# Raw-semaphore transformer layer: layernorm, 16-head causal attention with three-part bf16 scores, and a top-1 low-rank expert branch

A Trainium2 kernel in raw Bass, reviewed for correctness before it was run.

## The reference

~~~python
import numpy as np
import jax
import jax.numpy as jnp
def _softmax(x, axis=-1):
    return jax.nn.softmax(x, axis=axis)
def _gelu(x):
    return jax.nn.gelu(x, approximate=True)
def _silu(x):
    return jax.nn.silu(x)
def _sigmoid(x):
    return jax.nn.sigmoid(x)
def _layernorm(x, axis=-1, eps=1e-05):
    m = jnp.mean(x, axis=axis, keepdims=True)
    v = jnp.var(x, axis=axis, keepdims=True)
    return (x - m) / jnp.sqrt(v + eps)
def _scatter_add(tgt, idx, src, axis=0):
    return tgt.at[idx].add(src)
def _segment_sum(src, seg, n):
    return jax.ops.segment_sum(src, seg, n)
kernel_name = 'mk_prb_d1_jaxref_r8_7d2753'
def setup_inputs(seed: int=0):
    np.random.seed(seed)
    _w = jnp.asarray
    def _L0_attn_setup():
        import jax, jax.numpy as jnp
        import numpy as np
        N_HEADS = 16
        key = jax.random.key(seed)
        ks = jax.random.split(key, 9)
        B, S, D = (2, 256, 256)
        s = 0.02
        return {'X': jax.random.normal(ks[0], (B, S, D), jnp.float32), 'Wq': jax.random.normal(ks[1], (D, D), jnp.float32) * s, 'bq': jax.random.normal(ks[2], (D,), jnp.float32) * s, 'Wk': jax.random.normal(ks[3], (D, D), jnp.float32) * s, 'bk': jax.random.normal(ks[4], (D,), jnp.float32) * s, 'Wv': jax.random.normal(ks[5], (D, D), jnp.float32) * s, 'bv': jax.random.normal(ks[6], (D,), jnp.float32) * s, 'Wo': jax.random.normal(ks[7], (D, D), jnp.float32) * s, 'bo': jax.random.normal(ks[8], (D,), jnp.float32) * s}
    _L0_attn_in = _L0_attn_setup()
    def _L0_ffn_setup():
        import jax, jax.numpy as jnp
        import numpy as np
        RANK = 64
        SCALING = 1.0 / RANK
        TEMPERATURE = 1.0
        key = jax.random.key(seed)
        k_x, k_a, k_b, k_w = jax.random.split(key, 4)
        B_, S, D = (4, 256, 256)
        E, R, O = (8, RANK, 256)
        x = jax.random.normal(k_x, (B_, S, D), dtype=jnp.float32)
        A = jax.random.normal(k_a, (E, R, D), dtype=jnp.float32) * (1.0 / np.sqrt(D))
        Bw = jax.random.normal(k_b, (E, O, R), dtype=jnp.float32) * 0.02
        Wr = jax.random.normal(k_w, (E, D), dtype=jnp.float32) * (1.0 / np.sqrt(D))
        br = jnp.zeros((E,), dtype=jnp.float32)
        return {'x': x, 'A': A, 'B': Bw, 'Wr': Wr, 'br': br}
    _L0_ffn_in = _L0_ffn_setup()
    _d = {'L0_attn_X': _L0_attn_in['X'], 'L0_attn_Wq': _L0_attn_in['Wq'], 'L0_attn_bq': _L0_attn_in['bq'], 'L0_attn_Wk': _L0_attn_in['Wk'], 'L0_attn_bk': _L0_attn_in['bk'], 'L0_attn_Wv': _L0_attn_in['Wv'], 'L0_attn_bv': _L0_attn_in['bv'], 'L0_attn_Wo': _L0_attn_in['Wo'], 'L0_attn_bo': _L0_attn_in['bo'], 'L0_ffn_A': _L0_ffn_in['A'], 'L0_ffn_B': _L0_ffn_in['B'], 'L0_ffn_Wr': _L0_ffn_in['Wr'], 'L0_ffn_br': _L0_ffn_in['br']}
    _x0 = _d['L0_attn_X']
    _d['L0_attn_X'] = jax.random.normal(jax.random.fold_in(jax.random.key(seed), 1), (1, 1024, 256), dtype=_x0.dtype)
    del _x0
    return _d
def reference(L0_attn_X, L0_attn_Wq, L0_attn_bq, L0_attn_Wk, L0_attn_bk, L0_attn_Wv, L0_attn_bv, L0_attn_Wo, L0_attn_bo, L0_ffn_A, L0_ffn_B, L0_ffn_Wr, L0_ffn_br):
    def _L0_attn_ref(X, Wq, bq, Wk, bk, Wv, bv, Wo, bo):
        import jax, jax.numpy as jnp
        import numpy as np
        N_HEADS = 16
        B, S, D = X.shape
        H = N_HEADS
        d_head = D // H
        scale = jnp.asarray(1.0 / np.sqrt(np.sqrt(d_head)), X.dtype)
        Q = (X @ Wq.T + bq).reshape(B, S, H, d_head) * scale
        K = (X @ Wk.T + bk).reshape(B, S, H, d_head) * scale
        V = (X @ Wv.T + bv).reshape(B, S, H, d_head)
        scores = jnp.einsum('bqhd,bkhd->bhqk', Q, K)
        causal = jnp.tril(jnp.ones((S, S), bool))
        scores = jnp.where(causal[None, None], scores, -jnp.inf)
        attn = jax.nn.softmax(scores.astype(jnp.float32), axis=-1).astype(X.dtype)
        out = jnp.einsum('bhqk,bkhd->bqhd', attn, V).reshape(B, S, D)
        return out @ Wo.T + bo
    def _L0_ffn_ref(x, A, B, Wr, br):
        import jax, jax.numpy as jnp
        import numpy as np
        RANK = 64
        SCALING = 1.0 / RANK
        TEMPERATURE = 1.0
        batch, seq, d = x.shape
        E, out_dim = (B.shape[0], B.shape[1])
        x_flat = x.reshape(-1, d)
        logits = (x_flat @ Wr.T + br) / TEMPERATURE
        probs = jax.nn.softmax(logits, axis=-1)
        expert_idx = jnp.argmax(probs, axis=-1)
        expert_weight = jnp.max(probs, axis=-1)
        h = jnp.einsum('nd,erd->ner', x_flat, A)
        y = jnp.einsum('ner,eor->neo', h, B) * SCALING
        sel = jnp.take_along_axis(y, expert_idx[:, None, None], axis=1)[:, 0, :]
        out_flat = sel * expert_weight[:, None]
        return out_flat.reshape(batch, seq, out_dim)
    x = L0_attn_X
    xn = _layernorm(x, axis=-1)
    x = x + _L0_attn_ref(xn, L0_attn_Wq, L0_attn_bq, L0_attn_Wk, L0_attn_bk, L0_attn_Wv, L0_attn_bv, L0_attn_Wo, L0_attn_bo) + _L0_ffn_ref(xn, L0_ffn_A, L0_ffn_B, L0_ffn_Wr, L0_ffn_br)
    return x
_drawn_inputs = setup_inputs
def setup_inputs(seed=0):
    import zlib
    import numpy as np
    out = dict(_drawn_inputs(seed))
    spreads = {'L0_ffn_br': (0.0, 2.0)}
    factors = {'L0_attn_Wq': 8.0,
     'L0_attn_bq': 8.0,
     'L0_attn_Wk': 8.0,
     'L0_attn_bk': 64.0,
     'L0_attn_Wv': 6.465,
     'L0_attn_bv': 8.0,
     'L0_attn_Wo': 5.095,
     'L0_attn_bo': 7.977,
     'L0_ffn_A': 8.0,
     'L0_ffn_B': 8.0,
     'L0_ffn_Wr': 8.0}
    for name, (base, spread) in spreads.items():
        noise = np.random.default_rng([zlib.crc32(name.encode()), seed]).standard_normal(out[name].shape)
        drawn = base * np.exp(spread * noise) if base else spread * noise
        out[name] = jnp.asarray(drawn.astype(out[name].dtype))
    for name, factor in factors.items():
        out[name] = (out[name] * factor).astype(out[name].dtype)
    return out
~~~

## The kernel

A first version; none has passed the check yet.

The kernel computes the whole layer on five engines with hand-written semaphores. It makes Q and K in fp32, cuts each into three bf16 parts and stacks six products per head dimension, so that a bf16 matmul gives near-fp32 scores. A separate score pass finds each query's causal maximum, which is appended to the query stack as two bf16 rows. Exponentials then need no further shift, and a ones column in `v_aug` yields the denominators. The expert branch masks all experts' hidden rows with a one-hot choice and runs in the PSUM banks that later hold the scores.

~~~python
from contextlib import ExitStack
import concourse.bass as bass
from concourse import mybir
F32 = mybir.dt.float32
BF16 = mybir.dt.bfloat16
ALU = mybir.AluOpType
ACT = mybir.ActivationFunctionType
AX = mybir.AxisListType
P = 128
LOW = -3.0e38
EPS = 1e-5
def layer_kernel(nc, X, Wq, bq, Wk, bk, Wv, bv, Wo, bo, A, B, Wr, br, out):
    _, S, D = X.shape
    E, R, _ = A.shape
    H = 16
    DH = D // H
    SCALE = DH ** -0.25
    T = S // P
    C = D // P
    ER = E * R
    ERC = ER // P
    HALF = S // 2
    HB = HALF // P
    G = 4
    PARTS = 6
    KR = PARTS * DH
    MR = KR + 2
    VW = 32
    NP = 3
    LAG = 2
    units = [(0, 0), (0, 1), (1, 1), (2, 1), (3, 1), (1, 0), (2, 0), (3, 0)]
    NU = len(units)
    steps = [(u, kb) for u, (g, j) in enumerate(units) for kb in range(HB * (j + 1))]
    NS = len(steps)
    first_step = [min(s for s in range(NS) if steps[s][0] == u) for u in range(NU)]
    last_step = [max(s for s in range(NS) if steps[s][0] == u) for u in range(NU)]
    diagonal = [kb >= HB * units[u][1] for u, kb in steps]
    hidden_before = [sum(diagonal[:s]) for s in range(NS + 1)]
    mx_tiles = []
    for u, (g, j) in enumerate(units):
        for qb in range(HB * j, HB * j + HB):
            for h in range(G):
                if j:
                    mx_tiles.append((u, qb, h, 0, HALF))
                mx_tiles.append((u, qb, h, HALF * j, P * (qb - HB * j + 1)))
    mx_end = [max(i for i, t in enumerate(mx_tiles) if t[0] == u) + 1 for u in range(NU)]
    DUE = 3
    PRE = 44
    def mx_by(s):
        for u in range(1, NU):
            due = first_step[u] - DUE
            if s < due:
                s0 = first_step[u - 1] - DUE if u > 1 else -1
                n0 = mx_end[u - 1] if u > 1 else PRE
                return n0 + (mx_end[u] - n0) * (s - s0) // (due - s0)
        return mx_end[-1]
    fills = [("wk", 0), ("wq", 0), ("x", 0), ("x", 1), ("kq", 0), ("kq", 1), ("x", 2), ("x", 3),
             ("kq", 2), ("kq", 3), ("wr", 0), ("lg", 0), ("wv", 0)] \
        + [("at", c) for c in range(C)] + [("kq", i) for i in range(4, 8)] \
        + [("v", i) for i in range(T // 2)] + [("bt", i) for i in range(2)] + [("wo", 0)]
    NB = 4
    for t in range(T + 2):
        if t < T:
            fills.append(("h", t))
        if 1 <= t <= T:
            fills.append(("ht", t - 1))
        if t >= 2:
            fills.append(("y", t - 2))
    reader = {"wk": "act", "wq": "act", "x": "act", "kq": "act", "wr": "act", "lg": "dve", "wv": "act",
              "at": "act", "v": "dve", "bt": "act", "wo": "act", "h": "dve", "ht": "act", "y": "dve"}
    def read_by(i):
        who = reader[fills[i][0]]
        return who, sum(reader[f[0]] == who for f in fills[:i + 1])
    at_fill = {f: i for i, f in enumerate(fills)}
    pe_jobs = []
    done = 0
    n_h = at_fill[("h", 0)]
    for i, f in enumerate(fills):
        pe_jobs.append(("fill", (f,)))
        share = PRE * (i + 1 - n_h) // (len(fills) - n_h)
        while i >= n_h and done < share:
            pe_jobs.append(("mx", (done,)))
            done += 1
        if f == ("y", 4):
            assert done >= mx_end[0]
            pe_jobs.append(("m", (0,)))
    END = NS + 8
    turn_at = {last_step[u] + 3: u for u in range(NU)}
    m_at = {first_step[u] - DUE + 1: u for u in range(1, NU)}
    hT_at, out_at = {}, {}
    for n, u in enumerate((4, NU - 1)):
        tail = 0 if u == NU - 1 else 1
        for i in range(2):
            hT_at.setdefault(last_step[u] + 3 + tail * (1 + i), []).append(2 * n + i)
            out_at.setdefault(last_step[u] + 3 + tail * (3 + i), []).append(2 * n + i)
    for s in range(END):
        if s < NS:
            pe_jobs.append(("st", (s,)))
        while done < mx_by(s):
            pe_jobs.append(("mx", (done,)))
            done += 1
        if s in m_at:
            pe_jobs.append(("m", (m_at[s],)))
        if LAG <= s < NS + LAG:
            pe_jobs.append(("pv", (s - LAG,)))
        if s in turn_at:
            pe_jobs.append(("turn", (turn_at[s],)))
        for n in hT_at.get(s, []):
            pe_jobs.append(("hT", (n,)))
        for n in out_at.get(s, []):
            pe_jobs.append(("out", (n,)))
    assert done == len(mx_tiles)
    misc_uses = [(w, k[0]) for w, k in pe_jobs if w in ("m", "turn", "hT") or (w == "out" and k[0] < 2)]
    dve_jobs = []
    for w, k in pe_jobs:
        if w == "fill":
            what, i = k[0]
            if what == "kq":
                dve_jobs.append(("cut", (i,)))
            elif what == "lg":
                dve_jobs.append(("lg", ()))
            elif what in ("v", "h", "y"):
                dve_jobs.append((what, (i,)))
            if k[0] == ("kq", 5):
                dve_jobs.append(("choice", ()))
        elif w in ("mx", "out"):
            dve_jobs.append((w, k))
        elif w == "turn":
            dve_jobs.append(("norm", k))
    act_jobs = {}
    for at, u in m_at.items():
        act_jobs.setdefault(at + 1, []).append(("m", u))
    for u in range(NU):
        act_jobs.setdefault(last_step[u] + 3, []).append(("acc", u))
    for at, ns in hT_at.items():
        act_jobs.setdefault(at + 1, []).extend(("hT", n) for n in ns)
    kq_items = [(w, c, j) for c in range(C) for j in range(2) for w in ("k", "q")]
    with ExitStack() as ctx:
        def sb(name, shape, dt=F32):
            return ctx.enter_context(nc.sbuf_tensor(name, shape, dt))
        def sem(name):
            return ctx.enter_context(nc.semaphore(name))
        x_sb = sb("x_sb", [P, T, D])
        xn_sb = sb("xn_sb", [P, T, D])
        xnT = sb("xnT", [P, C, S])
        w_raw = {n: sb(f"{n}_raw", [P, C, D]) for n in ("wk", "wq", "wv", "wo")}
        w_T = {n: sb(f"{n}_T", [P, C, D]) for n in ("wk", "wq", "wv", "wo")}
        a_raw = sb("a_raw", [P, ERC, D])
        a_T = sb("a_T", [P, C, ER])
        b_raw = sb("b_raw", [P, C, E, R])
        b_T = sb("b_T", [P, ERC, D])
        wr_raw = sb("wr_raw", [E, D])
        wr_T = sb("wr_T", [P, C, E])
        bias_k = sb("bias_k", [P, C])
        bias_q = sb("bias_q", [P, C])
        half_bias = {"k": sb("half_bk", [P, C]), "q": sb("half_bq", [P, C])}
        bv_all = sb("bv_all", [P, D])
        bo_all = sb("bo_all", [P, D])
        br_all = sb("br_all", [P, E])
        ident = sb("ident", [P, P])
        ident_bf = sb("ident_bf", [P, P], BF16)
        causal = sb("causal", [P, HALF])
        prio = sb("prio", [P, E])
        stats = sb("stats", [P, T, 6])
        mv = sb("mv", [P, T, 2])
        veps = sb("veps", [P, T])
        std = sb("std", [P, T])
        rstd = sb("rstd", [P, T])
        nmr = sb("nmr", [P, T])
        full = sb("full", [P, 2, HALF])
        rest = sb("rest", [P, 2, HALF])
        NPT = 4
        parts = sb("parts", [P, NPT, 3, HALF], BF16)
        stack = {"k": sb("k_stack", [P, H, S], BF16), "q": sb("q_stack", [P, H, S], BF16)}
        v_aug = sb("v_aug", [P, T, H, VW])
        prob = sb("prob", [P, NP, G, HALF])
        heads = xn_sb
        hm = sb("hm", [P, 2, ER])
        hmT = sb("hmT", [P, 2, ERC, P])
        acc_sb = hm
        headsT = hmT[:].rearrange("p b q n -> p b (q n)")
        masked = sb("masked", [P, 2, HALF], BF16)
        pm = sb("pm", [P, 2, 2, G, HB])
        mpart = sb("mpart", [P, 2, HB, 2, G], BF16)
        mrow = sb("mrow", [2 * G, 2, HALF], BF16)
        rsum = sb("rsum", [P, HB, G])
        lg = sb("lg", [P, T, E])
        ex = sb("ex", [P, T, E])
        cand = sb("cand", [P, T, E])
        onehot = sb("onehot", [P, T, E])
        r1 = sb("r1", [P, T])
        r2 = sb("r2", [P, T])
        r3 = sb("r3", [P, T])
        wgt = sb("wgt", [P, T])
        bank = [ctx.enter_context(nc.psum_tensor(f"bank{i}", [P, 512], F32)) for i in range(4)]
        mx_bank = bank[0:2]
        acc_bank = bank[2]
        misc = bank[3]
        def out_bank(n):
            return misc if n < 2 else mx_bank[n - 2]
        st = [ctx.enter_context(nc.psum_tensor(f"st{i}", [P, 2, 512], F32)) for i in range(2)]
        fill_bank = [st[0][:, 0, :], st[0][:, 1, :], st[1][:, 0, :], st[1][:, 1, :]]
        scratch = nc.dram_tensor("stack_scratch", (2 * C * 2, H // C, DH, PARTS, HALF), BF16, kind="Internal").ap()
        l_x = [sem(f"l_x{j}") for j in range(2)]
        l_w = {n: sem(f"l_{n}") for n in ("wk", "wq", "wv", "wo", "a", "b", "wr")}
        l_bkq = sem("l_bkq")
        l_bv = sem("l_bv")
        l_bo = sem("l_bo")
        l_br = sem("l_br")
        s_ident0 = sem("s_ident0")
        s_ident = sem("s_ident")
        s_const0 = sem("s_const0")
        s_causal = sem("s_causal")
        s_prio = sem("s_prio")
        s_vone = sem("s_vone")
        s_kone = sem("s_kone")
        s_veps = sem("s_veps")
        s_std = sem("s_std")
        s_nmr = sem("s_nmr")
        s_xn = sem("s_xn")
        s_bias = sem("s_bias")
        s_xb = sem("s_xb")
        filled = sem("filled")
        read_act = sem("read_act")
        read_dve = sem("read_dve")
        freed = {"act": read_act, "dve": read_dve}
        s_part1 = sem("s_part1")
        s_parts = sem("s_parts")
        s_scr = [sem(f"s_scr{i}") for i in range(8)]
        s_stack = [sem(f"s_stack{i}") for i in range(8)]
        s_lm = sem("s_lm")
        s_ex = sem("s_ex")
        dve_chain = sem("dve_chain")
        mx_ready = sem("mx_ready")
        mx_taken = sem("mx_taken")
        m_split = sem("m_split")
        m_turned = sem("m_turned")
        m_row = sem("m_row")
        m_there = [sem(f"m_there{u}") for u in range(NU)]
        st_ready = sem("st_ready")
        exp_done = sem("exp_done")
        hidden = sem("hidden")
        pv_done = sem("pv_done")
        acc_taken = sem("acc_taken")
        acc_turned = sem("acc_turned")
        heads_there = sem("heads_there")
        hT_ready = sem("hT_ready")
        hT_taken = sem("hT_taken")
        o_ready = sem("o_ready")
        o_there = sem("o_there")
        s_out = sem("s_out")
        block = ctx.enter_context(nc.Block())
        xin = X.rearrange("b (t p) c -> p (b t) c", p=P)
        xout = out.rearrange("b (t p) c -> p (b t) c", p=P)
        @block.sync
        def _(sp):
            sp.dma_start(x_sb[:, 0:HB, :], xin[:, 0:HB, :]).then_inc(l_x[0], 16)
            for n, w in (("wk", Wk), ("wq", Wq)):
                sp.dma_start(w_raw[n][:], w.rearrange("(a p) c -> p a c", p=P)).then_inc(l_w[n], 16)
            sp.dma_start(bias_k[:], bk.rearrange("(a p) -> p a", p=P), allow_slow_non_contiguous=True).then_inc(l_bkq, 16)
            sp.dma_start(bias_q[:], bq.rearrange("(a p) -> p a", p=P), allow_slow_non_contiguous=True).then_inc(l_bkq, 16)
            sp.dma_start(x_sb[:, HB:T, :], xin[:, HB:T, :]).then_inc(l_x[1], 16)
            sp.dma_start(wr_raw[:], Wr).then_inc(l_w["wr"], 16)
            sp.dma_start(br_all[:], br.partition_broadcast(P)).then_inc(l_br, 16)
            sp.dma_start(w_raw["wv"][:], Wv.rearrange("(a p) c -> p a c", p=P)).then_inc(l_w["wv"], 16)
            sp.dma_start(a_raw[:], A.rearrange("e r c -> (e r) c").rearrange("(a p) c -> p a c", p=P))\
              .then_inc(l_w["a"], 16)
            sp.dma_start(bv_all[:], bv.partition_broadcast(P)).then_inc(l_bv, 16)
            sp.dma_start(bo_all[:], bo.partition_broadcast(P)).then_inc(l_bo, 16)
            for a in range(C):
                sp.dma_start(b_raw[:, a], B[:, a * P:(a + 1) * P, :].rearrange("e p r -> p e r"))\
                  .then_inc(l_w["b"], 16)
            sp.dma_start(w_raw["wo"][:], Wo.rearrange("(a p) c -> p a c", p=P)).then_inc(l_w["wo"], 16)
            for i, (w, c, j) in enumerate(kq_items):
                sp.wait_ge(s_parts, i + 1)
                to = scratch[i].rearrange("h d s n -> (h d) s n")
                src = parts[:, i % NPT]
                runs = ((0, 0, 3), (3, 0, 2), (5, 0, 1)) if w == "q" else None
                if w == "q":
                    for s0, p0, n in runs:
                        sp.dma_start(to[:, s0:s0 + n, :], src[:, p0:p0 + n, :]).then_inc(s_scr[i], 16)
                else:
                    for s0, p0, n in ((0, 0, 3), (3, 1, 2), (5, 2, 1)):
                        sp.dma_start(to[:, s0:s0 + n, :],
                                     src[:, p0:p0 + 1, :].broadcast_to([P, n, HALF]))\
                          .then_inc(s_scr[i], 16)
                sp.wait_ge(s_scr[i], 48)
                sp.dma_start(stack[w][0:KR, c * 8:c * 8 + 8, j * HALF:(j + 1) * HALF],
                             scratch[i].rearrange("h d s n -> (d s) h n")).then_inc(s_stack[i], 16)
            for u, (g, j) in enumerate(units):
                sp.wait_ge(m_row, u + 1)
                for k in range(2):
                    sp.dma_start(stack["q"][KR + k:KR + k + 1, g * G:g * G + G, j * HALF:(j + 1) * HALF],
                                 mrow[k * G:(k + 1) * G, u % 2, :]).then_inc(m_there[u], 16)
            for n in range(4):
                sp.wait_ge(o_there, n + 1)
                t = (1 - n // 2) * HB + 2 * (n % 2)
                sp.dma_start(xout[:, t:t + 2, :], x_sb[:, t:t + 2, :]).then_inc(s_out, 16)
            sp.wait_ge(s_out, 16 * T // 2)
        @block.gpsimd
        def _(pool):
            nc.gpsimd.memset(ident[:], 0.0).then_inc(s_ident0, 1)
            pool.wait_ge(s_ident0, 1)
            nc.gpsimd.affine_select(out=ident[:], in_=ident[:], compare_op=ALU.not_equal, fill=1.0, base=0,
                                    pattern=[[-1, P]], channel_multiplier=1).then_inc(s_ident, 1)
            nc.gpsimd.memset(causal[:], 0.0).then_inc(s_const0, 1)
            pool.wait_ge(s_ident, 1)
            nc.gpsimd.tensor_copy(ident_bf[:], ident[:]).then_inc(s_ident, 1)
            pool.wait_ge(s_const0, 1)
            nc.gpsimd.affine_select(out=causal[:], in_=causal[:], compare_op=ALU.is_ge, fill=LOW,
                                    base=HALF - P, pattern=[[-1, HALF]], channel_multiplier=1)\
              .then_inc(s_causal, 1)
            for e in range(E):
                last = nc.gpsimd.memset(prio[:, e:e + 1], float(E - e))
            last.then_inc(s_prio, 1)
            nc.gpsimd.memset(v_aug[:, :, :, DH:VW], 0.0).then_inc(s_vone, 1)
            pool.wait_ge(s_vone, 1)
            nc.gpsimd.memset(v_aug[:, :, :, DH:DH + 1], 1.0).then_inc(s_vone, 1)
            pool.wait_ge(l_bo, 16)
            pool.wait_ge(s_xn, T)
            for t in range(T):
                last = nc.gpsimd.tensor_tensor(x_sb[:, t, :], x_sb[:, t, :], bo_all[:], ALU.add)
                last.then_inc(s_xb, 1)
            pool.wait_ge(s_xb, T)
            nc.gpsimd.memset(stack["k"][KR:MR, :, :], 1.0).then_inc(s_kone, 1)
            pool.wait_ge(s_kone, 1)
            for s, (u, kb) in enumerate(steps):
                if diagonal[s]:
                    pool.wait_ge(exp_done, 2 * s + 2)
                    seen = prob[:, s % NP, :, 0:P]
                    nc.gpsimd.affine_select(out=seen, in_=seen, compare_op=ALU.is_ge, fill=0.0, base=0,
                                            pattern=[[0, G], [1, P]], channel_multiplier=-1)\
                      .then_inc(hidden, 1)
        @block.scalar
        def _(act):
            def take(f):
                act.wait_ge(filled, at_fill[f] + 1)
                return fill_bank[at_fill[f] % NB]
            def copy_fill(f, dst):
                nc.scalar.copy(dst, take(f)[:, 0:dst.free_size()]).then_inc(read_act, 1)
            def std_of(j):
                act.wait_ge(s_veps, j + 1)
                nc.scalar.activation(std[:, j * HB:(j + 1) * HB], veps[:, j * HB:(j + 1) * HB], ACT.Sqrt)\
                  .then_inc(s_std, 1)
            def keys_queries(i):
                w, c, j = kq_items[i]
                src = take(("kq", i))
                if i >= 2:
                    act.wait_ge(s_parts, i - 1)
                if i >= NPT:
                    act.wait_ge(s_scr[i - NPT], 48)
                nc.scalar.activation(full[:, i % 2, :], src, ACT.Identity, bias=half_bias[w][:, c:c + 1],
                                     scale=SCALE)
                nc.scalar.activation(parts[:, i % NPT, 0, :], src, ACT.Identity,
                                     bias=half_bias[w][:, c:c + 1], scale=SCALE).then_inc(read_act, 1)
            def maximum_rows(u):
                act.wait_ge(m_turned, u + 1)
                if u >= 2:
                    act.wait_ge(m_there[u - 2], 32)
                nc.scalar.copy(mrow[:, u % 2, :], misc[0:2 * G, 0:HALF // 2].bitcast(BF16)).then_inc(m_row, 1)
            std_of(0)
            for f in fills:
                what, i = f
                if f == ("x", 2):
                    std_of(1)
                if f == ("kq", 0):
                    act.wait_ge(s_bias, 1)
                if reader[what] != "act":
                    continue
                if what in ("wk", "wq", "wv", "wo"):
                    copy_fill(f, w_T[what][:].rearrange("p c n -> p (c n)"))
                elif what == "x":
                    c, j = i % 2, i // 2
                    copy_fill(f, xnT[:, c, j * HALF:(j + 1) * HALF])
                elif what == "kq":
                    keys_queries(i)
                elif what == "wr":
                    copy_fill(f, wr_T[:].rearrange("p c n -> p (c n)"))
                elif what == "at":
                    copy_fill(f, a_T[:, i, :])
                elif what == "bt":
                    copy_fill(f, b_T[:, 2 * i:2 * i + 2, :].rearrange("p c n -> p (c n)"))
                elif what == "ht":
                    if i >= 2:
                        act.wait_ge(filled, at_fill[("y", i - 2)] + 1)
                    copy_fill(f, hmT[:, i % 2].rearrange("p c n -> p (c n)"))
                if f == ("wv", 0):
                    act.wait_ge(s_lm, 1)
                    nc.scalar.activation(ex[:], lg[:], ACT.Exp).then_inc(s_ex, 1)
                if f == ("ht", 4):
                    maximum_rows(0)
            def accumulators(u):
                act.wait_ge(pv_done, last_step[u] + 1)
                if u >= 2:
                    act.wait_ge(acc_turned, u - 1)
                nc.scalar.copy(acc_sb[:, u % 2, :], acc_bank[:]).then_inc(acc_taken, 1)
            def heads_turned(n):
                act.wait_ge(hT_ready, n + 1)
                if n >= C:
                    act.wait_ge(o_ready, C)
                nc.scalar.copy(headsT[:, n % C, :], misc[:]).then_inc(hT_taken, 1)
            for s in range(END + 2):
                for what, k in act_jobs.get(s, []):
                    {"m": maximum_rows, "acc": accumulators, "hT": heads_turned}[what](k)
                if s < NS:
                    u, kb = steps[s]
                    w = HALF - P * max(0, kb - HB * units[u][1])
                    for hp in range(2):
                        act.wait_ge(st_ready, 2 * s + hp + 1)
                        if s >= NP:
                            act.wait_ge(pv_done, s - NP + 1)
                        nc.scalar.activation(prob[:, s % NP, 2 * hp:2 * hp + 2, 0:w], st[hp][:, :, 0:w], ACT.Exp)\
                          .then_inc(exp_done, 1)
        @block.vector
        def _(dve):
            chain = [0]
            def link(ins):
                chain[0] += 1
                ins.then_inc(dve_chain, 1)
                dve.wait_ge(dve_chain, chain[0])
            def take(f):
                dve.wait_ge(filled, at_fill[f] + 1)
                return fill_bank[at_fill[f] % NB]
            for j in range(2):
                dve.wait_ge(l_x[j], 16)
                ts = range(j * HB, (j + 1) * HB)
                r = slice(j * HB, (j + 1) * HB)
                for t in ts:
                    last = nc.vector.bn_stats(stats[:, t, :], x_sb[:, t, :])
                link(last)
                for t in ts:
                    last = nc.vector.bn_aggr(mv[:, t, :], stats[:, t, :])
                link(last)
                nc.vector.tensor_scalar_add(veps[:, r], mv[:, r, 1], EPS).then_inc(s_veps, 1)
                dve.wait_ge(s_std, j + 1)
                link(nc.vector.reciprocal(rstd[:, r], std[:, r]))
                link(nc.vector.scalar_tensor_tensor(nmr[:, r], mv[:, r, 0], -1.0, rstd[:, r], ALU.mult, ALU.mult))
                for t in ts:
                    nc.vector.tensor_scalar(xn_sb[:, t, :], x_sb[:, t, :], rstd[:, t:t + 1], nmr[:, t:t + 1],
                                            ALU.mult, ALU.add).then_inc(s_xn, 1)
                if j == 0:
                    dve.wait_ge(l_bkq, 32)
                    nc.vector.tensor_scalar_mul(half_bias["k"][:], bias_k[:], SCALE)
                    nc.vector.tensor_scalar_mul(half_bias["q"][:], bias_q[:], SCALE).then_inc(s_bias, 1)
            def cut(i):
                slot = parts[:, i % NPT]
                dve.wait_ge(read_act, read_by(at_fill[("kq", i)])[1])
                link(nc.vector.tensor_tensor(rest[:, i % 2, :], full[:, i % 2, :], slot[:, 0, :], ALU.subtract))
                link(nc.vector.tensor_copy(slot[:, 1, :], rest[:, i % 2, :]))
                nc.vector.tensor_tensor(slot[:, 2, :], rest[:, i % 2, :], slot[:, 1, :], ALU.subtract)\
                  .then_inc(s_parts, 1)
            def router_logits():
                src = take(("lg", 0))[:, 0:T * E].rearrange("p (t e) -> p t e", e=E)
                dve.wait_ge(l_br, 16)
                nc.vector.tensor_tensor(lg[:], src, br_all[:].unsqueeze(1).broadcast_to([P, T, E]), ALU.add)\
                  .then_inc(read_dve, 1)
                dve.wait_ge(read_dve, read_by(at_fill[("lg", 0)])[1])
                link(nc.vector.reduce_max(r1[:], lg[:], AX.X))
                nc.vector.tensor_tensor(lg[:], lg[:], r1[:].unsqueeze(2).broadcast_to([P, T, E]), ALU.subtract)\
                  .then_inc(s_lm, 1)
            def router_choice():
                dve.wait_ge(s_ex, 1)
                dve.wait_ge(s_prio, 1)
                def each(r):
                    return r[:].unsqueeze(2).broadcast_to([P, T, E])
                link(nc.vector.reduce_sum(r1[:], ex[:], AX.X))
                link(nc.vector.reciprocal(r2[:], r1[:]))
                link(nc.vector.tensor_tensor(ex[:], ex[:], each(r2), ALU.mult))
                link(nc.vector.reduce_max(r3[:], ex[:], AX.X))
                nc.vector.tensor_scalar_mul(wgt[:], r3[:], 1.0 / R)
                link(nc.vector.tensor_tensor(cand[:], ex[:], each(r3), ALU.is_equal))
                link(nc.vector.tensor_tensor(cand[:], cand[:], prio[:].unsqueeze(1).broadcast_to([P, T, E]),
                                             ALU.mult))
                link(nc.vector.reduce_max(r1[:], cand[:], AX.X))
                link(nc.vector.tensor_tensor(onehot[:], cand[:], each(r1), ALU.is_equal))
            def values(i):
                src = take(("v", i)).rearrange("p (t h d) -> p t h d", t=2, d=DH)
                if i == 0:
                    dve.wait_ge(l_bv, 16)
                nc.vector.tensor_tensor(
                    v_aug[:, 2 * i:2 * i + 2, :, 0:DH], src,
                    bv_all[:].rearrange("p (h d) -> p h d", d=DH).unsqueeze(1).broadcast_to([P, 2, H, DH]),
                    ALU.add).then_inc(read_dve, 1)
            def chosen_rows(t):
                src = take(("h", t)).rearrange("p (e r) -> p e r", e=E)
                if t >= 2:
                    dve.wait_ge(filled, at_fill[("ht", t - 2)] + 1)
                nc.vector.tensor_tensor(hm[:, t % 2, :].rearrange("p (e r) -> p e r", e=E), src,
                                        onehot[:, t, :].unsqueeze(2).broadcast_to([P, E, R]), ALU.mult)\
                  .then_inc(read_dve, 1)
            def expert_out(t):
                src = take(("y", t))[:, 0:D]
                dve.wait_ge(s_xb, t + 1)
                nc.vector.scalar_tensor_tensor(x_sb[:, t, :], src, wgt[:, t:t + 1], x_sb[:, t, :], ALU.mult, ALU.add)\
                  .then_inc(read_dve, 1)
            def maximum(i):
                u, qb, h, k0, w = mx_tiles[i]
                j = units[u][1]
                dve.wait_ge(mx_ready, i + 1)
                src = mx_bank[i % 2]
                b = qb - HB * j
                if j and k0 == 0:
                    nc.vector.reduce_max(pm[:, u % 2, 0, h, b:b + 1], src[:, 0:w], AX.X).then_inc(mx_taken, 1)
                else:
                    nc.vector.tensor_tensor_reduce(
                        out=masked[:, i % 2, 0:w], in0=src[:, 0:w], in1=causal[:, HALF - w:HALF], scale=1.0, scalar=LOW,
                        op0=ALU.add, op1=ALU.max, accum_out=pm[:, u % 2, 1, h, b:b + 1]).then_inc(mx_taken, 1)
                if i + 1 == mx_end[u]:
                    dve.wait_ge(mx_taken, i + 1)
                    m = pm[:, u % 2, 1]
                    if j:
                        link(nc.vector.tensor_tensor(m, pm[:, u % 2, 0], m, ALU.max))
                    if u >= 2:
                        dve.wait_ge(m_turned, u - 1)
                    part = [mpart[:, u % 2, :, k, :].rearrange("p b h -> p h b") for k in range(2)]
                    link(nc.vector.tensor_scalar_mul(part[0], m, -1.0))
                    nc.vector.scalar_tensor_tensor(part[1], m, -1.0, part[0],
                                                   ALU.mult, ALU.subtract).then_inc(m_split, 1)
            def normalise(u):
                g, j = units[u]
                dve.wait_ge(acc_turned, u + 1)
                src = misc[:].rearrange("p (b h w) -> p b h w", b=HB, h=G)
                link(nc.vector.reciprocal(rsum[:], src[:, :, :, DH]))
                nc.vector.tensor_tensor(
                    heads[:, j * HB:(j + 1) * HB, g * G * DH:(g + 1) * G * DH].rearrange("p b (h d) -> p b h d", h=G),
                    src[:, :, :, 0:DH], rsum[:].unsqueeze(3).broadcast_to([P, HB, G, DH]), ALU.mult)\
                  .then_inc(heads_there, 1)
            def result(n):
                j = 1 - n // 2
                t = j * HB + 2 * (n % 2)
                dve.wait_ge(o_ready, n + 1)
                rows = x_sb[:, t:t + 2, :]
                nc.vector.tensor_tensor(rows, out_bank(n)[:].rearrange("p (t c) -> p t c", t=2), rows, ALU.add)\
                  .then_inc(o_there, 1)
            for what, k in dve_jobs:
                {"cut": cut, "lg": router_logits, "choice": router_choice, "v": values, "h": chosen_rows,
                 "y": expert_out, "mx": maximum, "norm": normalise, "out": result}[what](*k)
        @block.tensor
        def _(pe):
            def fill(f):
                i = at_fill[f]
                if i >= NB:
                    who, n = read_by(i - NB)
                    pe.wait_ge(freed[who], n)
                return fill_bank[i % NB]
            def turn(f, pairs):
                dst = fill(f)
                for k, (src, n) in enumerate(pairs):
                    last = nc.tensor.transpose(dst[:, k * n:k * n + n], src, ident[0:n, 0:n])
                last.then_inc(filled, 1)
            def read(f):
                who, n = read_by(at_fill[f])
                pe.wait_ge(freed[who], n)
            def do_fill(f):
                what, i = f
                if what in ("wk", "wq", "wv", "wo"):
                    pe.wait_ge(l_w[what], 16)
                    if f == fills[0]:
                        pe.wait_ge(s_ident, 1)
                    turn(f, [(w_raw[what][:, a, c * P:(c + 1) * P], P) for c in range(C) for a in range(C)])
                elif what == "x":
                    c, j = i % 2, i // 2
                    pe.wait_ge(s_xn, (j + 1) * HB)
                    turn(f, [(xn_sb[:, t, c * P:(c + 1) * P], P) for t in range(j * HB, (j + 1) * HB)])
                elif what == "wr":
                    pe.wait_ge(l_w["wr"], 16)
                    turn(f, [(wr_raw[:, c * P:(c + 1) * P], E) for c in range(C)])
                elif what == "at":
                    pe.wait_ge(l_w["a"], 16)
                    turn(f, [(a_raw[:, a, i * P:(i + 1) * P], P) for a in range(ERC)])
                elif what == "bt":
                    pe.wait_ge(l_w["b"], 32)
                    turn(f, [(b_raw[:, a, 2 * q:2 * q + 2, :].rearrange("p e r -> p (e r)"), P)
                             for q in (2 * i, 2 * i + 1) for a in range(C)])
                elif what == "kq":
                    w, c, j = kq_items[i]
                    dst = fill(f)
                    read(("w" + w, 0))
                    read(("x", 2 * j + 1))
                    for k in range(C):
                        last = nc.tensor.matmul(dst, w_T["w" + w][:, k, c * P:(c + 1) * P],
                                                xnT[:, k, j * HALF:(j + 1) * HALF], start=k == 0, stop=k == C - 1)
                    last.then_inc(filled, 1)
                elif what == "lg":
                    dst = fill(f)
                    read(("wr", 0))
                    read(("x", 3))
                    for t in range(T):
                        for k in range(C):
                            last = nc.tensor.matmul(dst[:, t * E:(t + 1) * E], xnT[:, k, t * P:(t + 1) * P],
                                                    wr_T[:, k, :], start=k == 0, stop=k == C - 1)
                    last.then_inc(filled, 1)
                elif what == "v":
                    dst = fill(f)
                    read(("wv", 0))
                    for t in range(2):
                        for k in range(C):
                            last = nc.tensor.matmul(dst[:, t * D:(t + 1) * D],
                                                    xnT[:, k, (2 * i + t) * P:(2 * i + t + 1) * P],
                                                    w_T["wv"][:, k, :], start=k == 0, stop=k == C - 1)
                    last.then_inc(filled, 1)
                elif what == "h":
                    dst = fill(f)
                    read(("at", C - 1))
                    for k in range(C):
                        last = nc.tensor.matmul(dst, xnT[:, k, i * P:(i + 1) * P], a_T[:, k, :],
                                                start=k == 0, stop=k == C - 1)
                    last.then_inc(filled, 1)
                elif what == "ht":
                    read(("h", i))
                    turn(f, [(hm[:, i % 2, q * P:(q + 1) * P], P) for q in range(ERC)])
                elif what == "y":
                    dst = fill(f)
                    read(("ht", i))
                    if i == 0:
                        read(("bt", 1))
                    for q in range(ERC):
                        last = nc.tensor.matmul(dst[:, 0:D], hmT[:, i % 2, q, :], b_T[:, q, :],
                                                start=q == 0, stop=q == ERC - 1)
                    last.then_inc(filled, 1)
            def mx(i):
                u, qb, h, k0, w = mx_tiles[i]
                g, j = units[u]
                if i >= 2:
                    pe.wait_ge(mx_taken, i - 1)
                if i == 0 or mx_tiles[i - 1][0] != u:
                    for n, (wh, c, jj) in enumerate(kq_items):
                        if c == g // 2 and (jj == j or (jj < j and wh == "k")):
                            pe.wait_ge(s_stack[n], 16)
                hh = g * G + h
                nc.tensor.matmul(mx_bank[i % 2][:, 0:w], stack["q"][0:KR, hh, qb * P:(qb + 1) * P],
                                 stack["k"][0:KR, hh, k0:k0 + w], start=True, stop=True).then_inc(mx_ready, 1)
            def free_misc(n):
                if n == 0:
                    return
                what, k = misc_uses[n - 1]
                if what == "m":
                    pe.wait_ge(m_row, k + 1)
                elif what == "turn":
                    pe.wait_ge(heads_there, k + 1)
                elif what == "hT":
                    pe.wait_ge(hT_taken, k + 1)
                else:
                    pe.wait_ge(o_there, k + 1)
            def m_turn(u):
                free_misc(misc_uses.index(("m", u)))
                pe.wait_ge(m_split, u + 1)
                if u == 0:
                    pe.wait_ge(s_ident, 2)
                for b in range(HB):
                    last = nc.tensor.transpose(misc[0:2 * G, b * P // 2:(b + 1) * P // 2].bitcast(BF16),
                                               mpart[:, u % 2, b].rearrange("p k h -> p (k h)"), ident_bf[:])
                last.then_inc(m_turned, 1)
            def acc_turn(u):
                free_misc(misc_uses.index(("turn", u)))
                pe.wait_ge(acc_taken, u + 1)
                for b in range(HB):
                    last = nc.tensor.transpose(misc[:, b * P:(b + 1) * P], acc_sb[:, u % 2, b * P:(b + 1) * P],
                                               ident[:])
                last.then_inc(acc_turned, 1)
            def hT(n):
                free_misc(misc_uses.index(("hT", n)))
                j = 1 - n // C
                pe.wait_ge(heads_there, NU if j == 0 else 5)
                c = n % C
                for b in range(HB):
                    last = nc.tensor.transpose(misc[:, b * P:(b + 1) * P], heads[:, j * HB + b, c * P:(c + 1) * P],
                                               ident[:])
                last.then_inc(hT_ready, 1)
            def project(n):
                if ("out", n) in misc_uses:
                    free_misc(misc_uses.index(("out", n)))
                pe.wait_ge(hT_taken, 2 if n < 2 else 4)
                dst = out_bank(n)
                for b in range(2):
                    for c in range(C):
                        q = 2 * (n % 2) + b
                        last = nc.tensor.matmul(dst[:, b * D:(b + 1) * D], headsT[:, c, q * P:(q + 1) * P],
                                                w_T["wo"][:, c, :], start=c == 0, stop=c == C - 1)
                last.then_inc(o_ready, 1)
            def scores(s):
                u, kb = steps[s]
                g, j = units[u]
                q0 = max(HALF * j, kb * P)
                w = HALF * (j + 1) - q0
                if s == first_step[u]:
                    pe.wait_ge(m_there[u], 32)
                for hp in range(2):
                    if s >= 1:
                        pe.wait_ge(exp_done, 2 * (s - 1) + hp + 1)
                    for h in range(2):
                        hh = g * G + 2 * hp + h
                        last = nc.tensor.matmul(st[hp][:, h, 0:w], stack["k"][0:MR, hh, kb * P:(kb + 1) * P],
                                                stack["q"][0:MR, hh, q0:q0 + w], start=True, stop=True)
                    last.then_inc(st_ready, 1)
            def weigh(s):
                u, kb = steps[s]
                g, j = units[u]
                q0 = max(0, kb * P - HALF * j)
                pe.wait_ge(exp_done, 2 * s + 2)
                if diagonal[s]:
                    pe.wait_ge(hidden, hidden_before[s] + 1)
                if kb == 0 and u >= 1:
                    pe.wait_ge(acc_taken, u)
                for h in range(G):
                    last = nc.tensor.matmul(acc_bank[h * VW:(h + 1) * VW, q0:HALF], v_aug[:, kb, g * G + h, :],
                                            prob[:, s % NP, h, 0:HALF - q0], start=kb == 0, stop=s == last_step[u])
                last.then_inc(pv_done, 1)
            for what, k in pe_jobs:
                if what == "st" and k[0] == 0:
                    for i in range(len(fills) - NB, len(fills)):
                        who, n = read_by(i)
                        pe.wait_ge(freed[who], n)
                    pe.wait_ge(s_vone, 2)
                    pe.wait_ge(s_kone, 1)
                {"fill": do_fill, "mx": mx, "m": m_turn, "turn": acc_turn, "hT": hT, "out": project,
                 "st": scores, "pv": weigh}[what](*k)
INS = ["L0_attn_X", "L0_attn_Wq", "L0_attn_bq", "L0_attn_Wk", "L0_attn_bk", "L0_attn_Wv", "L0_attn_bv", "L0_attn_Wo",
       "L0_attn_bo", "L0_ffn_A", "L0_ffn_B", "L0_ffn_Wr", "L0_ffn_br"]
def kernel(**inputs):
    import numpy as np
    import concourse.bacc as bacc
    from concourse.bass_utils import run_bass_kernel_spmd
    nc = bacc.Bacc("TRN2", target_bir_lowering=False, num_devices=1)
    arrays, args = {}, []
    for name in INS:
        a = np.ascontiguousarray(inputs[name])
        arrays[f"in_{name}"] = a
        args.append(nc.dram_tensor(f"in_{name}", a.shape, mybir.dt.from_np(a.dtype), kind="ExternalInput").ap())
    args.append(nc.dram_tensor("out_dram", inputs["L0_attn_X"].shape, F32, kind="ExternalOutput").ap())
    layer_kernel(nc, *args)
    r = run_bass_kernel_spmd(nc, [arrays], core_ids=[0])
    return r.results[0]["out_dram"]
~~~

## The check

The check is the build for the chip, then a run in the instruction-level simulator with its race detector on. The run must end, and the outputs must be finite and agree with the reference within bounds. The ways it can end:

A. it passes
B. a data race: two accesses to the same memory (SBUF, PSUM or DRAM) that nothing orders, a PSUM bank conflict among them
C. a semaphore race: a wait that different increments can meet, or an increment or clear that is not ordered with a wait and can change what the wait sees
D. deadlock or hang: instructions wait on each other for ever, whether the build finds the cycle, the simulator stops, or the run times out
E. NaN or inf turns up in an output or on the way
F. wrong values: finite, but they differ from the reference by more than the check allows
G. a read of memory that was never written or still holds another tile's data, or an access out of bounds
H. the build refuses the kernel: no space, an operand or instruction that the hardware rules do not allow, or a check of the builder such as low-precision accumulation
I. the chip stops the program with an error

## The review, before the run

**Space.** The SBUF tensors sum to about 204.7 KB per partition, largest the two stacks (64 KiB), `prob` (24 KiB) and `v_aug` (16 KiB). The Trainium skill's SBUF page gives about 208 KiB usable, so they fit. PSUM is four single banks plus two pairs, exactly eight. About 75 semaphores are used.

**Fill ring.** There are 50 fills over four banks. Fill i waits for the reader of fill i-4 through `freed[who]`, and each fill has exactly one increment of `read_act` or `read_dve`. The banks become `st` only after the last four fills are read.

**Key and query parts.** `full` is reused after `s_parts >= i-1`. A `parts` slot is reused after `s_scr[i-NPT]` reaches 48, the total of its three DMAs. The scratch is reloaded only after that same 48. The row order (d, s) agrees for both stacks, and the products are q0k0, q1k0, q2k0, q0k1, q1k1, q0k2.

**Maximum pass.** There are 192 tiles on two banks, with `mx_taken >= i-1`. The slice `causal[:, HALF - w:HALF]` allows y <= w-128+p, which is the diagonal rule. `LOW` stays finite in the bf16 `masked`. `mpart` and `mrow` slots wait on `m_turned` and on `m_there[u-2]` at 32.

**`s_causal` is never waited on.** DVE waits `s_prio` before any `maximum`. That increment sits on a later Pool instruction, so the causal mask is complete by then.

**Main loop.** `st[hp]` is rewritten after `exp_done >= 2(s-1)+hp+1`. A `prob` slot is rewritten after `pv_done >= s-2`, and `pv(s)` waits for both exps and, on diagonals, for `hidden`. The next unit's first `pv` waits `acc_taken`.

**Open groups in `acc_bank`.** Four accumulations share the bank, each in its own 32-partition quadrant. The skill's PSUM page says a first matmul clears written bits per bank and quadrant, so they do not disturb each other.

**`misc` bank and deadlock.** The tightest places are iterations 38 and 42.
- At 38, `turn(4)` waits `m_row >= 7`. ACT supplies it at its step 39, before `exp(39)`. Of the exponentials it needs only those through `exp(38)`, whose scores PE has already issued.
- At 42, the chain `m(7)`, `turn(5)`, `out(1)` resolves the same way: `o_there` 1, then `m_row` 8 at ACT step 43, then `heads_there` 6.
- `scores(first_step[u])` waits for rows that ACT copies one step earlier.
- In the fill phase, `maximum_rows(0)` follows the copy of `ht` 4, which is the last ACT result PE needs before `m(0)`.

**Aliases.** `acc_sb` is `hm`, `headsT` is `hmT` and `heads` is `xn_sb`. In each case PE's last read precedes, in PE order, the semaphore behind the new write. `mx_bank` is reused by `project(2)` and `project(3)` after `m_split` 8, which follows every maximum.

**DVE read-after-write.** Dependent pairs go through `link` or an equivalent self-wait, as in `cut`, `router_choice` and `normalise`.

**Neighbouring writes.** Pool's memset of `v_aug[..., DH:VW]` is not ordered with DVE's write of columns 0:DH. The bytes are disjoint, so only a detector using bounding ranges would object.

**Numerics.** The maximum rows carry a shift common to each query, so its rounding cancels. Scores have a standard deviation near 7. Unmasked diagonal exponents should stay far below 88, and `affine_select` replaces those entries. Denominators are near one or above. Router ties go to the first expert through `prio`.

**Least trust.** The row DMA into `stack["q"][KR + k:KR + k + 1, ...]` has a [1, 4, 512] destination and a [4, 512] source. The element counts and order agree, but the builder must accept unequal shapes. The width-changing `.bitcast(BF16)` on PSUM and the fp32 matmul output starting at partition 96 are the next acceptance risks.

Chances: A 62%, B 9%, C 2%, D 5%, E 2%, F 5%, G 2%, H 12%, I 1%.

Forecast: A

## The result

The version passed the check.

## Why

One run is shown: the build, the simulator and the race detector accepted the version. No earlier try and no run with a part left out is shown. The explanations below come from reading the code, and every slip named is not run.

**Startup between ACT and DVE.** DVE normalises both halves of X before its first `cut`, and the second half waits `dve.wait_ge(s_std, j + 1)`. ACT answers at `if f == ("x", 2):`, which stands before `("kq", 2)` in `fills`. Items 0 and 1 skip `act.wait_ge(s_parts, i - 1)`, so ACT reaches that point without any cut. If `("kq", 2)` stood first, PE's fill for it would wait in `read(("x", 2 * j + 1))` for ACT's copy of `("x", 3)`, which ACT makes later, while ACT waited for that fill and DVE for ACT's square root: a deadlock.

**First maximum rows.** ACT runs `maximum_rows(0)` at `if f == ("ht", 4):`. PE issues `m_turn(0)` after `("y", 4)`. Fill `("y", 4)` waits for no ACT result later than the copy of `ht` 4, and its bank was last held by that same fill. Moving PE's job to `("y", 5)` would need ACT's copy of `ht` 5, which ACT makes only after `maximum_rows(0)`: a deadlock.

**The `misc` bank.** `free_misc` makes each use wait for the reader of the use before it. At iteration 38 PE issues `st(38)`, then `m(6)`, then `turn(4)`.
- `turn(4)` waits `m_row >= 7`.
- ACT posts it at its step 39, before `exp(39)`, so the scores it needs are already issued.
- Had the job followed that step's exponentials, ACT would wait for `st(39)` behind PE's blocked `turn(4)`.

Iteration 42 resolves through `o_there` 1, `m_row` 8 and `heads_there` 6.

**Four open sums in `acc_bank`.** `acc_bank[h * VW:(h + 1) * VW, q0:HALF]` with `VW = 32` gives each head its own quadrant. By the written-bits rule the review cites, `start=kb == 0` for one head then leaves the others alone. At `kb == 0`, `q0` is 0, so every column is opened. With `VW` below 32, if the build took such start partitions at all, two heads would share a quadrant and one could clear the other's bits.

**Shared staging.** `full` is reused after `s_parts` shows the cut two items back. A `parts` slot is reused after `act.wait_ge(s_scr[i - NPT], 48)`, the total of its three DMAs. A wait for 16 could let ACT overwrite a slot still being read.

**Numerics.** Six bf16 products stand in for the fp32 product. The appended maximum is one shift per query and cancels between numerator and denominator. `affine_select` replaces masked diagonal entries with `fill=0.0`, so large finite exponentials there do no harm.

**Acceptance.** The pass shows that the builder took the row DMA with unequal shapes, the `.bitcast(BF16)` PSUM views and matmul output at partition 96. It also shows that the detector accepted Pool's `v_aug[:, :, :, DH:VW]` beside DVE's unordered columns `0:DH`.

**Not settled.** The margin to the error bound is not shown, nor how far the unmasked exponents stay from overflow on other inputs. The run does not separate the guards, so it does not show which are needed.

## On a chip

The pass leaves open how the ScalarE tables' `Exp` and `Sqrt` errors compare with the bound on a chip, and whether PSUM accesses ever collide there; no chip run is shown. The four open sums rest on the per-quadrant clearing that the Trainium skill's PSUM page reports as measured on trn2. That a later instruction's increment also covers an earlier unmarked write, as with `full` before `parts` on ACT, is relied on by the code and was accepted in this simulator run; no chip run is shown.

## The review in hindsight

The forecast was right. The deciding step was counting the `misc` bank at iterations 38 and 42. It placed ACT's copies before the same step's exponentials and found each wait met by work already issued. The quadrant argument for `acc_bank` closed the next risk, and the fill-phase remark about `ht` 4 was correct.

The review has gaps that the result did not punish. Its deadlock section skips the startup crossing. DVE wants `s_std` 2 before any `cut`, while ACT from item 2 on wants `s_parts`. The call of `std_of(1)` at `("x", 2)`, ahead of `("kq", 2)` in `fills`, keeps these apart.

It also did not remark that the write of `full` carries no increment. DVE's `cut` relies on the increment of the next ACT instruction, which writes `parts`.

Its place of least trust, the row DMA with a [1, 4, 512] destination and a [4, 512] source, was an open builder question that the code could not answer. The run answered it.

## What to carry to other kernels

When every engine runs a fixed job list, write the lists side by side and check that each blocking wait is met by work earlier in the other lists. Start with the prologue and with the iterations where a shared bank has several uses. For accumulations open together in one PSUM bank that each begin with `start=True`, check that each has its own 32-partition quadrant; a first matmul that opens every column used later, as here, is the simple case. When several DMAs share a semaphore, wait for the sum of their increments before reusing the buffer.
